# A change to a kernel

A Trainium2 kernel in raw Bass. Each change is traced through the code before it is run; then its result is given, and at the end why.

## The inputs

The reference program's inputs, by name, type and shape:

~~~text
x: float32 [8, 1024, 128]
adj: int32 [1024, 1024]
L0_gnn_Wq: float32 [128, 128]
L0_gnn_bq: float32 [128]
L0_gnn_Wk: float32 [128, 128]
L0_gnn_bk: float32 [128]
L0_gnn_Wv: float32 [128, 128]
L0_gnn_bv: float32 [128]
L0_gnn_Wo: float32 [128, 128]
L0_gnn_bo: float32 [128]
L0_gnn_gamma: float32 [128]
L0_gnn_beta: float32 [128]
L0_ffn_gate_w: float32 [128, 8]
L0_ffn_gate_b: float32 [8]
L0_ffn_W1: float32 [8, 128, 256]
L0_ffn_b1: float32 [8, 256]
L0_ffn_W2: float32 [8, 256, 128]
L0_ffn_b2: float32 [8, 128]
~~~

## The kernel

This version passes the check below. Parts that the changes do not touch are left out, as marked.

~~~python
from contextlib import ExitStack
import concourse.bass as bass
from concourse import mybir
ALU = mybir.AluOpType
ACT = mybir.ActivationFunctionType
AX = mybir.AxisListType
F32 = mybir.dt.float32
F16 = mybir.dt.float16
BF16 = mybir.dt.bfloat16
I32 = mybir.dt.int32
U32 = mybir.dt.uint32
P = 128
WSCALE = 256.0
QKSCALE = 64.0
EPS = 1e-5
LIMIT = 10.0
RSQRT_MAGIC = float(0x5F3759DF - 0x400000)
NEWTON = 3
STAT_STEPS = 7 + 3 * NEWTON
def gnn_moe(nc, x, adj, Wq, bq, Wk, bk, Wv, bv, Wo, bo, gamma, beta, gate_w, gate_b, W1, b1, W2, b2, out):
    NB, N, D = x.shape
    T = N // P
    HEADS, DH = 4, 32
    E, _, HID = W1.shape
    KH = HID // P
    HALF = N // 2
    TH = T // 2
    STEPS = 2 * T
    STACKS = 8
    GROUP = 8
    TAIL = 4
    RING = 12
    SPREADS = 8
    DEPTH = 2
    LAG = 13
    SHUFFLED = 2
    PAIRS = E * (E - 1) // 2
    CAP = NB * N
    DUMMY = PAIRS * CAP
    ROW = D + 5
    SHIFT, RSTD, SHARES, TOKEN = D, D + 1, D + 2, D + 4
    BLOCKS = (NB - 1) * N // P + PAIRS - 1
    SET = 2 * T
    DENSE = NB // 2
    GATED = (range(0, 2), range(2, 4), range(5, 7), range(7, 8))
    TURNED = (0, 1, 2, 3, 5, DENSE, 6, 7)
    SOONER = TURNED[0:2]
    SETS = len(GATED)
    AHEAD = 8
    ROWS = 12
    COPIES = 8
    TWOS = [range(i, min(i + 2, BLOCKS)) for i in range(0, BLOCKS, 2)]
    assert D == P and HEADS * DH == D and N == 1024 and HALF == 512 and KH == 2 and E == 8
    QSCALE = float(DH) ** -0.5
    SCORE = QKSCALE * QKSCALE
    ctx = ExitStack()
    with ctx:
        def sb(name, shape, dt):
            return ctx.enter_context(nc.sbuf_tensor(name, shape, dt))
        def sem(name):
            return ctx.enter_context(nc.semaphore(name))
# ... lines 62 to 68 left out
        earlier = sb("earlier", [P, P], BF16)
# ... lines 70 to 103 left out
        def prob_at(s, u):
            r = s % 4
            part = w_mem[2 * r + u][:, :] if r < 2 else prob_ring[:, (2 * (r - 2) + u) * 2 * HALF:(2 * (r - 2) + u + 1) * 2 * HALF]
            return part.rearrange("p (h n) -> p h n", h=2)
        def mask_at(t):
            return prob_ring[:, t * HALF:(t + 1) * HALF].bitcast(BF16).rearrange("p (k q) -> p k q", k=T)
# ... lines 110 to 137 left out
        TILES = NB * T
# ... lines 139 to 148 left out
        region, before, amount, offset, start, column, steps = [take(1) for _ in range(7)]
# ... lines 150 to 172 left out
        def w1_slot(u):
            return (qk_hi, qk_lo)[u % COPIES // 4][:, u % 4, :]
        blk_hi, blk_lo = [v[:, :, :].rearrange("p a n -> p (a n)").rearrange("p (r n) -> p r n", r=AHEAD)
                          for v in (xT_hi, xT_lo)]
        score_ps = ctx.enter_context(nc.psum_tensor("score_ps", [P, 4, HALF], F32))
        sum_ps = ctx.enter_context(nc.psum_tensor("sum_ps", [P, 2, HALF], F32))
        side_ps = ctx.enter_context(nc.psum_tensor("side_ps", [P, 2, HALF], F32))
        den_ps = side_ps[:, 1, 0:HALF // 2]
        qk_dram = nc.dram_tensor("qk_dram", (4, P, N), F16, kind="Internal").ap()
        rinv_dram = nc.dram_tensor("rinv_dram", (2, P, HALF // 2), F32, kind="Internal").ap()
        b2_dram = nc.dram_tensor("b2_dram", (2, E * E, 2 * P), F16, kind="Internal").ap()
        rows_dram = nc.dram_tensor("rows_dram", (DUMMY + P, ROW), F32, kind="Internal").ap()
        def side(i):
            return side_ps[:, i, :]
        def x2T_at(c):
            return x2T_mem[c % 4 // 2][:, c % 2, :]
        def turned_at(c):
            return score_ps[:, c if c < 4 else 0, :]
        def logits_at(g):
            return side(0) if g == 0 else score_ps[:, 2, HALF // 2:HALF] if g is None else score_ps[:, 2, :]
        def turn_no(b):
            return 2 * TURNED.index(b)
        def all_z(k):
            return score_ps[:, 1 + 2 * k, :]
        def all_y(u):
            return (sum_ps[:, 1, :], side(1))[u % 2].rearrange("p (t d) -> p t d", t=TH)
        def all_kept(u):
            return rspread[:, u % SPREADS, :].rearrange("p (t d) -> p t d", t=TH)
        def table_at(i):
            return score_ps[:, 2 * i, :]
        def side_tiles(i):
            return side_ps[:, i, :].rearrange("p (t d) -> p t d", t=TH)
# ... lines 205 to 207 left out
        adj_loaded = [sem(f"adj_loaded{t}") for t in range(T)]
        ffn_w_loaded = sem("ffn_w_loaded")
        w1_loaded = sem("w1_loaded")
        all_hi_ready = sem("all_hi_ready")
# ... lines 212 to 218 left out
        all_y_done = sem("all_y_done")
        all_y_kept = sem("all_y_kept")
        all_added = sem("all_added")
        all_stored = sem("all_stored")
# ... lines 223 to 302 left out
        blk_turned = sem("blk_turned")
# ... lines 304 to 312 left out
        LAST = NB - 1
        SIZES = [GROUP] * (LAST * STEPS // GROUP) + [TAIL] * (STEPS // TAIL)
        STARTS = [sum(SIZES[:G]) for G in range(len(SIZES) + 1)]
        def group_of(g):
            G = [STARTS[G] <= g < STARTS[G + 1] for G in range(len(SIZES))].index(True)
            return G, g - STARTS[G]
        SPREAD_BY = (7, 8, 8, 11, 13, 15, 17, 18, 19, 20, 21, 22, 23, 24, 25, 26)
        CHUNK_BY = (5, 6, 7, 8, 10, 11, 13, 14, 16, 18, 19, 20, 21, 22, 23, 24)
# ... lines 321 to 325 left out
        STORED = (LAST * STEPS) // GROUP + T // TAIL
        def loaded(g):
            return g < STEPS * LAST + T and group_of(g)[1] >= SHUFFLED
        def shuffles_by(g):
            return sum(not loaded(n) for n in range(g + 1))
        CONSTS = 5 + 2 + GROUP + TAIL + 1
        MORE_CONSTS = E + (E - 2) + 6
        GATE_OPS = 27
        TABLE_OPS = 29
        BATCHES = (range(0, 1), range(1, 2), range(2, NB - 4), range(NB - 4, NB))
        EARLY = 4
        def wait(eng, s, value):
            if not isinstance(value, int) or value > 0:
                eng.wait_ge(s, value)
        def batches(body):
            for b in range(NB):
                body(b)
        def stacks_of(i):
            return ((qstack, (0, 0, 1, 1)), (kstack, (0, 1, 0, 1)))[i]
        out_rows = out.rearrange("b n d -> (b n) d")
        def x1_tiles(b):
            return x1_rows(b)[:, :, 0:D]
        def x1_rows(first, end=None):
            end = first + 1 if end is None else end
            return x1[:, first:end, :].rearrange("p b (t c) -> p (b t) c", c=ROW)
        block = ctx.enter_context(nc.Block())
        @block.sync
        def _(sp):
            def load_x(i):
                first, end = BATCHES[i].start, BATCHES[i].stop
                sp.dma_start(x1_rows(first, end)[:, :, 0:D],
                             x[first:end].rearrange("b (t p) d -> p (b t) d", p=P)).then_inc(x_loaded[i], 16)
# ... lines 358 to 423 left out
            for k in range(KH):
                sp.dma_start(w2_k[k][:, :].rearrange("p (e d) -> p e d", e=E),
                             W2.rearrange("e (k p) d -> k p e d", p=P)[k]).then_inc(ffn_w_loaded, 16)
            sp.wait_ge(res_ready, 2 * LAST)
            sp.dma_start(b2_raw, b2).then_inc(ffn_w_loaded, 16)
            sp.wait_ge(b2_ready, 1)
            for e in range(2):
# ... lines 431 to 442 left out
            def load_places(c):
                last = min(4 * c + 4, BLOCKS)
                sp.load(places[c % 2][0:2 * (last - 4 * c)], row_table[0:1, 8 * c:2 * last])
# ... lines 446 to 450 left out
            def load_b2(i):
                pair_at = sp.snap(places[i // 4 % 2][2 * (i % 4) + 1], min_val=0, max_val=E * E - 1)
                sp.dma_start(b2_ring[0:2, i % AHEAD, :],
                             b2_dram[:, bass.ds(pair_at, 1), :].rearrange("i o d -> i (o d)")).then_inc(b2_loaded[i % AHEAD], 16)
# ... lines 455 to 626 left out
        def _(act):
# ... lines 628 to 648 left out
            def post_y(n, tiles):
                if tiles[0] == 0:
                    act.wait_ge(shift2_ready, n + 1)
                for t in tiles:
                    ins = act.activation(res[:, n % 2, t, :], res[:, n % 2, t, :], ACT.Identity,
                                         bias=shift2[:, n % 2, t:t + 1], scale=rstd2[:, n % 2, t:t + 1])
                if tiles[-1] == TH - 1:
                    ins.then_inc(y_ready, 1)
            def xT_high(bb, c, bank=0):
                act.wait_ge(xT_done, 2 * bb + c + 1)
                act.activation(xT_hi[:, c, :], side(bank), ACT.Copy).then_inc(xT_hi_ready, 1)
# ... lines 660 to 714 left out
                    if first and EARLY + 2 * s < T:
                        limit_copy(EARLY + 2 * s)
                        limit_copy(EARLY + 2 * s + 1)
                    if s > DEPTH:
                        ctx_copy(b, s - DEPTH - 1)
                    elif not first:
                        ctx_copy(b - 1, s - DEPTH - 1 + STEPS)
                    if not last:
                        if s - first in (1, 2):
                            xT_high(b + 1, s - first - 1)
                        if s - first in (3, 4, 5, 6):
                            qk_high(b + 1, s - first - 3)
                        if s in (10, 11):
                            v_copy(b + 1, 1 - par, s - 10)
                    exp(b, s, 1)
                    if not last:
                        if s - first in (6, 8):
                            store_parts(b + 1, (s - first - 6) // 2)
                    if s == 0 and not first and not last:
                        prep_xn(b + 1, range(TH, T))
                    if s in (1, 2) and first:
                        prep_xn(b + 1, range((s - 1) * TH, s * TH))
                    if s == STEPS - 1 and b + 2 < NB:
                        prep_xn(b + 2, range(TH))
                    if s == 3 and not first and not second:
                        post_y(2 * b - 3, range(TH))
                    if s in (12, 13) and not first and not last:
                        post_y(2 * b - 2, (range(0, 2), range(2, TH))[s - 12])
                    if s in (8, 9, 10, 11) and last:
                        n = s - 8
                        x2(SOONER[n // 2], range(n % 2 * TH, n % 2 * TH + TH))
            batches(body)
            def x2T_copy(c):
                act.wait_ge(x2T_done, c + 1)
                if c == 0:
                    act.wait_ge(parts_stored[0], 32 * NB)
                    act.wait_ge(parts_stored[1], 32 * NB)
                wait(act, gate_done, c - 3)
                half = c - turn_no(DENSE)
                if half in (0, 1):
                    act.activation(xT_hi[:, half, :], turned_at(c), ACT.Copy).then_inc(all_hi_ready, 1)
                if half in (4, 5):
                    act.wait_ge(all_lo_ready, half - 3)
                act.activation(x2T_at(c), turned_at(c), ACT.Copy).then_inc(x2T_ready, 1)
            def gate_exponent(g):
                act.wait_ge(gate_dve, GATE_OPS * g + 3)
                own = z[:, 0:T * len(GATED[g]), :]
                act.activation(own, own, ACT.Exp).then_inc(gate_exp, 1)
            def all_exponent():
                act.wait_ge(all_gate, 3)
                own = all_share[:, :, :]
                act.activation(own, own, ACT.Exp).then_inc(all_exp, 1)
            def w1_high(k):
                if k == 0:
                    act.wait_ge(w1_loaded, 16 * KH)
                    act.wait_ge(ctx_done, STEPS * NB - 1)
                    act.wait_ge(den_added, STEPS * NB - 1)
                act.activation(w1_split[:, :, 0, k, :], w1_raw[k][:, :].rearrange("p (e n) -> p e n", e=E), ACT.Copy,
                               scale=WSCALE).then_inc(w1_hi_ready, 1)
            def turned(b):
                x2T_copy(turn_no(b))
                x2T_copy(turn_no(b) + 1)
            def all_gelu(u):
                wait(act, all_y_done, u - 1)
                for k in range(KH):
                    act.wait_ge(all_z_done, KH * u + k + 1)
                    act.activation(all_hid[:, u % 2, k, :], all_z(k), ACT.Gelu, bias=vec[:, k, u % E:u % E + 1],
                                   scale=1.0 / WSCALE).then_inc(all_gelu_done, 1)
            def all_out(u):
                act.wait_ge(all_y_done, u + 1)
                if u == 0:
                    act.wait_ge(chunk_added, STEPS * NB)
                wait(act, all_added, TH * (u - SPREADS + 1))
                act.activation(all_kept(u), all_y(u), ACT.Copy).then_inc(all_y_kept, 1)
            ctx_copy(LAST, STEPS - 3)
            turned(0)
            post_y(2 * LAST - 2, range(TH))
            ctx_copy(LAST, STEPS - 2)
            turned(1)
            gate_exponent(0)
            ctx_copy(LAST, STEPS - 1)
            x2(2, range(T))
            turned(2)
            x2(3, range(T))
            post_y(2 * LAST - 1, range(TH))
            turned(3)
            w1_high(0)
            w1_high(1)
            gate_exponent(1)
            x2(5, range(T))
            turned(5)
            x2(DENSE, range(T))
            turned(DENSE)
            x2(6, range(T))
            all_gelu(0)
            turned(6)
            all_gelu(1)
            all_out(0)
            gate_exponent(2)
            all_exponent()
            post_y(2 * LAST, range(TH))
            post_y(2 * LAST + 1, range(TH))
            for u in range(2, 6):
                all_gelu(u)
                all_out(u - 1)
            for half in range(2):
                x2(7, range(half * TH, half * TH + TH))
                all_gelu(6 + half)
                all_out(5 + half)
            turned(7)
            all_gelu(8)
            all_out(7)
            gate_exponent(3)
            for u in range(9, 2 * E):
                all_gelu(u)
                all_out(u - 1)
            all_out(2 * E - 1)
            def blk_high(j):
                r, n = TWOS[j].start % AHEAD, len(TWOS[j])
                act.wait_ge(blk_turned, j + 1)
                wait(act, z_done, 2 * (TWOS[j].stop - AHEAD))
                act.activation(blk_hi[:, r:r + n, :], side_tiles(j % 2)[:, 0:n, :], ACT.Copy).then_inc(blk_hi_ready, 1)
            experts = [[act.alloc_register(f"expert_{j}_{n}") for n in range(8)] for j in range(2)]
            def load_experts(c):
                last = min(4 * c + 4, BLOCKS)
                act.load(experts[c % 2][0:2 * (last - 4 * c)], act_table[0:1, 8 * c:2 * last])
            def gelu(i, e):
                u = 2 * i + e
                no = act.snap(experts[i // 4 % 2][2 * (i % 4) + e], min_val=0, max_val=E - 1)
                act.wait_ge(z_done, u + 1)
                wait(act, y_done, 2 * (i - 4) + e + 1)
                for k in range(KH):
                    ins = act.activation(hid[:, i % 4, e, k, :], score_ps[:, u % 4, k * P:k * P + P], ACT.Gelu,
                                         bias=vec[:, k, bass.ds(no, 1)], scale=1.0 / WSCALE)
                ins.then_inc(gelu_done, 1)
            act.wait_ge(table_ready, 2)
            load_experts(0)
            for j in range(2):
                blk_high(j)
            for j in range(len(TWOS)):
                if j % 2 == 0 and TWOS[j].start + 4 < BLOCKS:
                    load_experts(j // 2 + 1)
                for i in TWOS[j]:
                    gelu(i, 0)
                    gelu(i, 1)
                if j + 2 < len(TWOS):
                    blk_high(j + 2)
        @block.vector
        def _(dve):
            def rsqrt(part, bb, n, st, mean, sq, var_, y, shift, step, done):
                at = STAT_STEPS * bb
                if part == 0:
                    dve.wait_ge(step, at + 1)
                    dve.tensor_tensor(mean[:, 0:n], st[:, 0:n, 1], st[:, 0:n, 4], ALU.add)
                    dve.tensor_tensor(var_[:, 0:n], st[:, 0:n, 2], st[:, 0:n, 5], ALU.add)
                    dve.tensor_tensor(sq[:, 0:n], st[:, 0:n, 1], st[:, 0:n, 4], ALU.subtract).then_inc(step, 1)
                    dve.wait_ge(step, at + 2)
                    dve.tensor_tensor(sq[:, 0:n], sq[:, 0:n], sq[:, 0:n], ALU.mult).then_inc(step, 1)
                    dve.tensor_scalar(mean[:, 0:n], mean[:, 0:n], -0.5, None, ALU.mult)
                if part == 1:
                    dve.wait_ge(step, at + 3)
                    dve.scalar_tensor_tensor(out=var_[:, 0:n], in0=sq[:, 0:n], scalar=D / 4.0, in1=var_[:, 0:n],
                                             op0=ALU.mult, op1=ALU.add).then_inc(step, 1)
                    dve.wait_ge(step, at + 4)
                    dve.tensor_scalar(var_[:, 0:n], var_[:, 0:n], 0.5 / D, 0.5 * EPS, ALU.mult, ALU.add).then_inc(step, 1)
                if part == 2:
                    dve.wait_ge(step, at + 5)
                    dve.tensor_scalar(y[:, 0:n].bitcast(I32), var_[:, 0:n].bitcast(I32), 1, None,
                                      ALU.logical_shift_right).then_inc(step, 1)
                    dve.wait_ge(step, at + 6)
                    dve.tensor_scalar(y[:, 0:n].bitcast(I32), y[:, 0:n].bitcast(I32), -1.0, RSQRT_MAGIC,
                                      ALU.mult, ALU.add).then_inc(step, 1)
                if part >= 3:
                    i = part - 3
                    dve.wait_ge(step, at + 7 + 3 * i)
                    dve.tensor_tensor(sq[:, 0:n], y[:, 0:n], y[:, 0:n], ALU.mult).then_inc(step, 1)
                    dve.wait_ge(step, at + 8 + 3 * i)
                    dve.scalar_tensor_tensor(out=sq[:, 0:n], in0=sq[:, 0:n], scalar=-1.0, in1=var_[:, 0:n],
                                             op0=ALU.mult, op1=ALU.mult).then_inc(step, 1)
                    dve.wait_ge(step, at + 9 + 3 * i)
                    dve.scalar_tensor_tensor(out=y[:, 0:n], in0=sq[:, 0:n], scalar=1.5, in1=y[:, 0:n],
                                             op0=ALU.add, op1=ALU.mult).then_inc(step, 1)
                    if i == NEWTON - 1:
                        dve.wait_ge(step, at + STAT_STEPS)
                        dve.tensor_tensor(shift[:, 0:n], mean[:, 0:n], y[:, 0:n], ALU.mult).then_inc(done, 1)
            def batches_at(i):
                return BATCHES[3].start if i == 3 else 0
            def prep_stats(i, batches):
                dve.wait_ge(x_loaded[i], 16)
                for bb in batches:
                    for t in range(T):
                        ins = dve.bn_stats(stats[:, (bb - batches_at(i)) * T + t, :], x1_tiles(bb)[:, t, :])
                    ins.then_inc(norm_step, 1)
            def prep_moments(i, batches):
                for bb in batches:
                    dve.wait_ge(norm_step, STAT_STEPS + bb)
                    for t in range(T):
                        ins = dve.bn_aggr(x1_rows(bb)[:, t, SHIFT:SHIFT + 2], stats[:, (bb - batches_at(i)) * T + t, :])
                if batches[-1] == BATCHES[i][-1]:
                    ins.then_inc(moments_ready, 1)
            def prep_rsqrt():
                for part in range(6):
                    rsqrt(part, 0, T, stats[:, 0:T, :], mean, msq, var_e, rstd, shift, norm_step, shift_ready)
            def xT_low(bb, c, bank=0):
                dve.wait_ge(xT_hi_ready, 2 * bb + c + 1)
                dve.tensor_tensor(xT_lo[:, c, :], side(bank), xT_hi[:, c, :], ALU.subtract).then_inc(xT_lo_ready, 1)
            def qk_low(bb, i, bank=0):
                dve.wait_ge(qk_hi_ready, 4 * bb + i + 1)
                dve.scalar_tensor_tensor(out=qk_lo[:, i, :], in0=side(bank), scalar=qk_bias[:, i // 2:i // 2 + 1],
                                         in1=qk_hi[:, i, :], op0=ALU.add, op1=ALU.subtract).then_inc(qk_lo_ready, 1)
            def copy_consts():
                dve.wait_ge(consts_made, MORE_CONSTS - 1)
                dve.tensor_copy(token_no[:], xn[:, 2, 0, 0:TILES].bitcast(I32)).then_inc(zeros_made, 1)
                dve.tensor_copy(pair_no[:], xn[:, 2, 1, 0:PAIRS].bitcast(I32)).then_inc(zeros_made, 1)
                dve.tensor_copy(lane[:], xn[:, 2, 2, 0:1].bitcast(I32)).then_inc(zeros_made, 1)
# ... lines 930 to 939 left out
            def invert(G):
                dve.wait_ge(den_added, STARTS[G + 1])
                wait(dve, rinv_stored, 16 * min(G, STORED))
                wait(dve, rspread_ready, shuffles_by(STARTS[G] - 1) if G else 0)
                dve.reciprocal(rinv[:], den_ps).then_inc(rinv_ready, 1)
            def spread(b, s):
                g = STEPS * b + s
                G, j = group_of(g)
                if j == 0:
                    dve.wait_ge(rinv_ready, G + 1)
                wait(dve, chunk_added, g - SPREADS + 1)
                for c in range(2):
                    ins = dve.stream_shuffle(rspread[:, s % SPREADS, c * (HALF // 2):(c + 1) * (HALF // 2)], rinv[:],
                                             [2 * j + c] * DH)
                ins.then_inc(rspread_ready, 1)
# ... lines 955 to 1010 left out
            def stats_of(b):
                gate_stats(b, 0)
                gate_stats(b, 1)
                gate_moments(b)
# ... lines 1015 to 1063 left out
            def per_tile(v, n):
                return v[:, 0:n].rearrange("p (t o) -> p t o", o=1).to_broadcast([P, n, E])
            def per_expert(v, n):
                return v[:, :].rearrange("p (o e) -> p o e", o=1).to_broadcast([P, n, E])
            def gate_logits(g):
                at, n = GATE_OPS * g, T * len(GATED[g])
                own, largest = z[:, 0:n, :], total[:, 0:n]
                dve.wait_ge(gate_done, turn_no(GATED[g][-1]) + 2)
                dve.tensor_tensor(own, logits_at(g)[:, 0:n * E].rearrange("p (t e) -> p t e", e=E),
                                  per_expert(gate_b_bc, n), ALU.add).then_inc(gate_dve, 1)
                dve.wait_ge(gate_dve, at + 1)
                dve.tensor_reduce(largest, own, AX.X, ALU.max).then_inc(gate_dve, 1)
                dve.wait_ge(gate_dve, at + 2)
                dve.tensor_tensor(own, own, per_tile(total, n), ALU.subtract).then_inc(gate_dve, 1)
# ... lines 1078 to 1087 left out
            def gate_choice(g):
                at, n = GATE_OPS * g, T * len(GATED[g])
                exps, probs, others = z[:, 0:n, :], prob[:, 0:n, :], rest[:, 0:n, :]
                first, second, lower, higher, kept, swapped, three, pairs = [
                    v[:, 0:n] for v in (rank1, rank2, low, high, keep, swap, tri, pair)]
                dve.wait_ge(gate_exp, g + 1)
                dve.tensor_reduce(total[:, 0:n], exps, AX.X, ALU.add).then_inc(gate_dve, 1)
                dve.wait_ge(gate_dve, at + 4)
                dve.reciprocal(total[:, 0:n], total[:, 0:n]).then_inc(gate_dve, 1)
                dve.wait_ge(gate_dve, at + 5)
                dve.tensor_tensor(probs, exps, per_tile(total, n), ALU.mult).then_inc(gate_dve, 1)
                dve.wait_ge(gate_dve, at + 6)
                top(gate_dve, at + 6, n, probs, best, rank1)
                dve.tensor_tensor(others, per_expert(rank, n), per_tile(rank1, n), ALU.is_equal).then_inc(gate_dve, 1)
                dve.wait_ge(gate_dve, at + 11)
                dve.scalar_tensor_tensor(out=others, in0=others, scalar=-2.0, in1=probs, op0=ALU.mult,
                                         op1=ALU.add).then_inc(gate_dve, 1)
                dve.wait_ge(gate_dve, at + 12)
                top(gate_dve, at + 12, n, others, next_best, rank2)
                dve.tensor_tensor(lower, first, second, ALU.max)
                dve.tensor_tensor(higher, first, second, ALU.min)
                dve.tensor_tensor(kept, first, second, ALU.is_gt).then_inc(gate_dve, 1)
                dve.wait_ge(gate_dve, at + 17)
                dve.scalar_tensor_tensor(out=three, in0=lower, scalar=-3.0, in1=lower, op0=ALU.add, op1=ALU.mult)
                dve.tensor_scalar(swapped, kept, -1.0, 1.0, ALU.mult, ALU.add).then_inc(gate_dve, 1)
                dve.wait_ge(gate_dve, at + 18)
                wait(dve, slot_ready, g)
                dve.scalar_tensor_tensor(out=pairs, in0=three, scalar=0.5, in1=higher, op0=ALU.mult,
                                         op1=ALU.add).then_inc(gate_dve, 1)
                dve.wait_ge(gate_dve, at + 19)
                if g == 0:
                    dve.wait_ge(zeros_made, 5)
                wait(dve, prefix_done, g)
                dve.tensor_tensor(chosen[:, SET - n:SET, :], pair_no[:, :].rearrange("p (o r) -> p o r", o=1).to_broadcast([P, n, PAIRS]),
                                  pairs.rearrange("p (t o) -> p t o", o=1).to_broadcast([P, n, PAIRS]),
                                  ALU.is_equal).then_inc(gate_dve, 1)
                for v, (value, which) in enumerate(((best, kept), (next_best, swapped), (best, swapped), (next_best, kept))):
                    ins = dve.scalar_tensor_tensor(out=share[v][:, 0:n], in0=value[:, 0:n], scalar=1.0, in1=which, op0=ALU.mult,
                                                   op1=ALU.mult)
                ins.then_inc(gate_dve, 1)
                dve.wait_ge(gate_dve, at + 21)
                rows = x1_rows(GATED[g].start, GATED[g].stop)
                for v in range(2):
                    ins = dve.tensor_tensor(rows[:, :, SHARES + v], share[2 * v][:, 0:n], share[2 * v + 1][:, 0:n], ALU.add)
                ins.then_inc(shares_ready, 1)
            def gate_slots(g):
                at, n = GATE_OPS * g + 21, T * len(GATED[g])
                before_this = sum_ps[:, 0, 0:(SET + 1) * PAIRS].rearrange("p (t r) -> p t r", r=PAIRS)
                places, rows, pairs = place[:, 0:n, :], at_row[:, 0:n], pair[:, 0:n]
                dve.wait_ge(prefix_done, g + 1)
                dve.tensor_tensor(places, before_this[:, SET - n:SET, :],
                                  count.rearrange("p (o r) -> p o r", o=1).to_broadcast([P, n, PAIRS]),
                                  ALU.add).then_inc(gate_dve, 1)
                dve.wait_ge(gate_dve, at + 1)
                dve.tensor_tensor(count, before_this[:, SET, :], count, ALU.add).then_inc(gate_dve, 1)
                dve.tensor_tensor(places, places, chosen[:, SET - n:SET, :], ALU.mult).then_inc(gate_dve, 1)
                dve.wait_ge(gate_dve, at + 3)
                dve.tensor_reduce(rows, places, AX.X, ALU.add).then_inc(gate_dve, 1)
                dve.wait_ge(gate_dve, at + 4)
                dve.scalar_tensor_tensor(out=rows, in0=pairs, scalar=float(CAP), in1=rows, op0=ALU.mult,
                                         op1=ALU.add).then_inc(gate_dve, 1)
                dve.wait_ge(gate_dve, at + 5)
                dve.tensor_copy(slot[:, T * GATED[g].start:T * GATED[g].stop], rows).then_inc(gate_dve, 1)
                dve.wait_ge(gate_dve, at + 6)
                dve.tensor_copy(rows, pairs).then_inc(slot_ready, 1)
# ... lines 1153 to 1183 left out
            def all_low(half):
                c = turn_no(DENSE) + half
                dve.wait_ge(x2T_ready, c + 1)
                dve.wait_ge(all_hi_ready, half + 1)
                dve.tensor_tensor(xT_lo[:, half, :], x2T_at(c), xT_hi[:, half, :], ALU.subtract).then_inc(all_lo_ready, 1)
            def all_combine(units):
                for u in units:
                    half, e = u // E, u % E
                    dve.wait_ge(all_y_kept, u + 1)
                    if u == 0:
                        dve.wait_ge(all_shares, 1)
                    for t in range(TH):
                        if e:
                            dve.wait_ge(all_added, TH * (u - 1) + t + 1)
                        row = x1_tiles(DENSE)[:, half * TH + t, :]
                        dve.scalar_tensor_tensor(out=row, in0=all_kept(u)[:, t, :], scalar=all_share[:, half * TH + t, e:e + 1],
                                                 in1=row, op0=ALU.mult, op1=ALU.add).then_inc(all_added, 1)
            def w1_low(k):
                dve.wait_ge(w1_hi_ready, k + 1)
                dve.scalar_tensor_tensor(out=w1_split[:, :, 1, k, :], in0=w1_raw[k][:, :].rearrange("p (e n) -> p e n", e=E),
                                         scalar=WSCALE, in1=w1_split[:, :, 0, k, :], op0=ALU.mult,
                                         op1=ALU.subtract).then_inc(w1_split_ready, 1)
            def b2_parts():
                dve.tensor_scalar(b2_split[:, 0, :], b2_raw, WSCALE, None, ALU.mult).then_inc(b2_step, 1)
                dve.wait_ge(b2_step, 1)
                dve.scalar_tensor_tensor(out=b2_split[:, 1, :], in0=b2_raw, scalar=WSCALE, in1=b2_split[:, 0, :], op0=ALU.mult,
                                         op1=ALU.subtract).then_inc(b2_ready, 1)
            def table():
                def step(k):
                    dve.wait_ge(table_step, k)
                def summed(v, n):
                    return v[:, 16 - n:16 - n + PAIRS]
# ... lines 1216 to 1271 left out
                dve.tensor_scalar(pair_row, rows[:, 0, :], float(E), None, ALU.mult).then_inc(table_step, 1)
                dve.tensor_scalar(row_table.rearrange("p (n e) -> p e n", e=2)[:, 0, :], rows[:, 2, :], 1.0, None, ALU.mult)
                step(25)
                dve.scalar_tensor_tensor(out=row_table.rearrange("p (n e) -> p e n", e=2)[:, 1, :], in0=rows[:, 1, :], scalar=1.0,
                                         in1=pair_row, op0=ALU.mult, op1=ALU.add)
                for e in range(2):
                    dve.tensor_scalar(pe_table.rearrange("p (n e) -> p e n", e=2)[:, e, :], rows[:, e, :], float(P), None, ALU.mult)
                for e in range(2):
                    ins = dve.tensor_scalar(act_table.rearrange("p (n e) -> p e n", e=2)[:, e, :], rows[:, e, :], 1.0, None,
                                            ALU.mult)
                ins.then_inc(table_ready, 2)
                dve.wait_ge(valid_spread, 1)
                dve.tensor_scalar(barred, table_at(1)[:, 2 * P:3 * P], lane[:, 0:1], None,
                                  ALU.is_le).then_inc(table_step, 1)
                step(26)
                dve.scalar_tensor_tensor(out=barred, in0=table_at(1)[:, P:2 * P], scalar=lane[:, 0:1], in1=barred, op0=ALU.is_gt,
                                         op1=ALU.add).then_inc(table_step, 1)
                step(27)
                dve.tensor_scalar(barred, barred, float(2 * CAP), None, ALU.mult).then_inc(table_ready, 1)
            def blk_norm(i):
                row = blk[:, i % ROWS, :]
                dve.wait_ge(blk_loaded[i % ROWS], 16 * (i // ROWS + 1))
                wait(dve, blk_turned, (i - AHEAD) // 2 + 1)
                dve.tensor_scalar(blk_x2[:, i % AHEAD, :], row[:, 0:D], row[:, RSTD:RSTD + 1], row[:, SHIFT:SHIFT + 1], ALU.mult,
                                  ALU.add).then_inc(blk_normed, 1)
            def blk_low(j):
                r, n = TWOS[j].start % AHEAD, len(TWOS[j])
                dve.wait_ge(blk_hi_ready, j + 1)
                wait(dve, z_done, 2 * (TWOS[j].stop - AHEAD))
                dve.tensor_tensor(blk_lo[:, r:r + n, :], side_tiles(j % 2)[:, 0:n, :], blk_hi[:, r:r + n, :],
                                  ALU.subtract).then_inc(blk_lo_ready, 1)
            experts = [[dve.alloc_register(f"expert_{j}_{n}") for n in range(8)] for j in range(2)]
            def load_experts(c):
                last = min(4 * c + 4, BLOCKS)
                dve.load(experts[c % 2][0:2 * (last - 4 * c)], pe_table[0:1, 8 * c:2 * last])
            def w1_copy(i, e):
                u = 2 * i + e
                at = dve.snap(experts[i // 4 % 2][2 * (i % 4) + e], min_val=0, max_val=(E - 1) * P)
                wait(dve, z_done, u - COPIES + 1)
                dve.tensor_copy(w1_slot(u), w1_parts[:, bass.ds(4 * at, 4 * P)]).then_inc(w1_copied, 1)
            def aim(j):
                first, end, n = TWOS[j].start, TWOS[j].stop, len(TWOS[j])
                for i in TWOS[j]:
                    dve.wait_ge(blk_loaded[i % ROWS], 16 * (i // ROWS + 1))
                    wait(dve, stored[i % AHEAD], 16 * (i // AHEAD))
                dve.scalar_tensor_tensor(out=target[:, first % AHEAD:first % AHEAD + n],
                                         in0=blk[:, first % ROWS:first % ROWS + n, TOKEN],
                                         scalar=float(CAP - 1), in1=barred[:, first:end], op0=ALU.min,
                                         op1=ALU.max).then_inc(target_ready, n)
            def combine(i):
                row = blk[:, i % ROWS, :]
                dve.wait_ge(y_done, 2 * i + 2)
                dve.scalar_tensor_tensor(out=stage[:, i % AHEAD, :], in0=sum_ps[:, i % 2, 0:P], scalar=row[:, SHARES:SHARES + 1],
                                         in1=row[:, 0:D], op0=ALU.mult, op1=ALU.add).then_inc(half_done, 1)
                dve.wait_ge(half_done, i + 1)
                dve.scalar_tensor_tensor(out=stage[:, i % AHEAD, :], in0=sum_ps[:, i % 2, P:2 * P],
                                         scalar=row[:, SHARES + 1:SHARES + 2], in1=stage[:, i % AHEAD, :], op0=ALU.mult,
                                         op1=ALU.add).then_inc(rows_ready, 1)
            def late_context(s):
                return ctx_sb[:, (STEPS * LAST + s) % RING, :]
            def late_products(steps):
                for s in steps:
                    dve.wait_ge(ctx_copied, STEPS * LAST + s + 1)
                    dve.wait_ge(rspread_ready, shuffles_by(STEPS * LAST + s))
                    dve.tensor_tensor(late_context(s), late_context(s), rspread[:, s % SPREADS, :], ALU.mult).then_inc(tail_step, 1)
            def late_sums():
                total = late_context(T)
                for k in range(1, T):
                    dve.wait_ge(tail_step, T + k - 1)
                    last = k == T - 1
                    if last:
                        dve.wait_ge(chunk_added, STEPS * LAST + T)
                        dve.wait_ge(wo_done, 2 * LAST)
                    ins = dve.tensor_tensor(ctxT[:, 1, :] if last else total, total, late_context(T + k), ALU.add)
                    ins.then_inc(chunk_added if last else tail_step, T if last else 1)
            def last_final(half):
                n = 2 * LAST + half
                dve.wait_ge(x_beta_ready, NB)
                dve.wait_ge(y_ready, n + 1)
                dve.wait_ge(x1_ready, n + 1)
                dve.tensor_tensor(res[:, half, :, :], res[:, half, :, :], rows_bc[:, 1:2, :].to_broadcast([P, TH, P]),
                                  ALU.mult).then_inc(y_scaled, 1)
                dve.wait_ge(y_scaled, n + 1)
                x1_half = x1_tiles(LAST)[:, half * TH:half * TH + TH, :]
                dve.tensor_tensor(x1_half, res[:, half, :, :], x1_half, ALU.add).then_inc(x1_ready, 1)
            spread(LAST, STEPS - TAIL - 2)
            spread(LAST, STEPS - TAIL - 1)
            dve.wait_ge(exp_done, 2 * STEPS * NB)
            dve.wait_ge(rows_begun, 16 * (PAIRS + 1))
            dve.memset(chosen[:, SET, :], 0.0).then_inc(zeros_made, 1)
            dve.memset(count, 0.0).then_inc(zeros_made, 1)
            for v in (needs, ends_a, ends_b):
                dve.memset(v[:, 0:16], 0.0)
            dve.tensor_copy(x1_rows(0, NB)[:, :, TOKEN], token_no[:])
            stats_of(5)
            gate_logits(0)
            gate_choice(0)
            late_products(range(T, T + TAIL))
            gate_slots(0)
            stats_of(6)
            gate_logits(1)
            gate_choice(1)
            invert(len(SIZES) - 1)
            w1_low(0)
            w1_low(1)
            gate_slots(1)
            all_low(0)
            all_low(1)
            dve.wait_ge(ffn_w_loaded, 16 * (KH + 1))
            b2_parts()
            for j in range(TAIL):
                spread(LAST, STEPS - TAIL + j)
            late_products(range(T + TAIL, STEPS))
            late_sums()
            post_res(LAST, 0)
            post_stats(2 * LAST)
            post_moments(2 * LAST)
            post_res(LAST, 1)
            post_stats(2 * LAST + 1)
            post_moments(2 * LAST + 1)
            gate_logits(2)
            all_logits()
            gate_choice(2)
            last_final(0)
            last_final(1)
            gate_slots(2)
            stats_of(7)
            all_choice()
            all_combine(range(0, 4))
            gate_logits(3)
            gate_choice(3)
            all_combine(range(4, 6))
            gate_slots(3)
            dve.wait_ge(wo_done, 2 * NB)
            dve.memset(ctxT[:, :, :], 0.0).then_inc(b2_cleared, 1)
            table()
            dve.wait_ge(table_ready, 3)
            dve.wait_ge(w1_split_ready, KH)
            all_combine(range(6, 2 * E))
            load_experts(0)
            for i in range(4):
                w1_copy(i, 0)
                w1_copy(i, 1)
            for j in range(3):
                for i in TWOS[j]:
                    blk_norm(i)
            for j in range(2):
                blk_low(j)
            for j in range(len(TWOS)):
                if j + 3 < len(TWOS):
                    for i in TWOS[j + 3]:
                        blk_norm(i)
                if j + 2 < len(TWOS):
                    if j % 2 == 0:
                        load_experts(j // 2 + 1)
                    for i in TWOS[j + 2]:
                        w1_copy(i, 0)
                        w1_copy(i, 1)
                    blk_low(j + 2)
                aim(j)
                for i in TWOS[j]:
                    combine(i)
        @block.tensor
        def _(pe):
            def turn(dst, src, idn):
                return pe.transpose(dst, src, idn)
            def three(dst, a_hi, a_lo, b_hi, b_lo):
                pe.matmul(dst, a_hi, b_hi, start=True, stop=False)
                pe.matmul(dst, a_hi, b_lo, start=False, stop=False)
                return pe.matmul(dst, a_lo, b_hi, start=False, stop=True)
            pe.wait_ge(consts_ready, 5 + 2)
            pe.wait_ge(w_loaded, 16 * 8)
            for i in range(4):
                ins = turn(side_tiles(0)[:, i, :], wqkvo_raw[:, i, :], ident[:])
            ins.then_inc(w_turned, 1)
            pe.matmul(side(1)[:, 0:E * KH + 3], vec_raw, ident[0:E * KH + 3, 0:E * KH + 3],
                      start=True, stop=True).then_inc(w_turned, 1)
            def xT(bb, c, bank=0):
                pe.wait_ge(xn_ready, 2 * bb + c + 1)
                for t in range(TH):
                    ins = turn(side_tiles(bank)[:, t, :], xn[:, bb % 3, c * TH + t, :], ident[:])
                ins.then_inc(xT_done, 1)
            def qk_proj(bb, i, bank=0):
                c = i % 2
                pe.wait_ge(xT_lo_ready, 2 * bb + c + 1)
                three(side(bank), wqkv_hi[:, i // 2, :], wqkv_lo[:, i // 2, :], xT_hi[:, c, :],
                      xT_lo[:, c, :]).then_inc(qk_proj_done, 1)
            def v_proj(bb, c, bank=0):
                for t in range(TH):
                    ins = three(side_tiles(bank)[:, t, :], xT_hi[:, c, t * P:t * P + P], xT_lo[:, c, t * P:t * P + P],
                                wqkv_hi[:, 2, :], wqkv_lo[:, 2, :])
                ins.then_inc(v_proj_done, 1)
            def scores(b, par, s, u):
                k, half = s % T, s // T
                if b == 0 and s == 0 and u == 0:
                    pe.wait_ge(stacked_half, 16 * STACKS)
                if (s == T // 2 if b == 0 else s == 0) and u == 0:
                    pe.wait_ge(stacked, 16 * STACKS * (b + 1))
                wait(pe, clip_done, 2 * STEPS * b + 2 * s + u - 1)
                for h in (2 * u, 2 * u + 1):
                    ins = pe.matmul(score_ps[:, h, :], kstack[:, par, h, k * P:k * P + P],
                                    qstack[:, par, h, half * HALF:half * HALF + HALF], start=True, stop=True)
                ins.then_inc(qk_done, 1)
            def contexts(b, par, s):
                k, g = s % T, STEPS * b + s
                if s == 0:
                    pe.wait_ge(v_ready, 2 * b + 2)
                pe.wait_ge(exp_done, 2 * g + 2)
                wait(pe, ctx_copied, g - 1)
                for h in range(HEADS):
                    head = slice(DH * h, DH * h + DH)
                    ins = pe.matmul(sum_ps[head, s % 2, :], v_sb[:, par, k, head], prob_at(s, h // 2)[:, h % 2, :],
                                    start=True, stop=True, tile_position=(0, DH * h))
                ins.then_inc(ctx_done, 1)
            def denominators(b, s):
                G, j = group_of(STEPS * b + s)
                columns = gather if SIZES[G] == GROUP else gather_last
                if b == 0 and s == 0:
                    pe.wait_ge(consts_ready, CONSTS)
                if j == 0:
                    wait(pe, rinv_ready, G)
                pe.wait_ge(exp_done, 2 * (STEPS * b + s) + 2)
                for c in range(2):
                    for h in range(HEADS):
                        ins = pe.matmul(den_ps[DH * h:DH * h + DH, :], columns[:, j, 1 - c:DH + 1 - c],
                                        prob_at(s, h // 2)[:, h % 2, c * (HALF // 2):(c + 1) * (HALF // 2)],
                                        start=(j == 0 and c == 0), stop=(j == SIZES[G] - 1 and c == 1),
                                        tile_position=(0, DH * h))
                ins.then_inc(den_added, 1)
            def wo(n):
                pe.matmul(side_tiles(0), ones_row[:], bo_parts[:, :].rearrange("p (o d) -> p o d", o=1).to_broadcast([P, TH, P]),
                          start=True, stop=False)
                pe.wait_ge(chunk_added, T * (n + 1))
                for t in range(TH):
                    ins = pe.matmul(side_tiles(0)[:, t, :], ctxT[:, n % 2, t * P:t * P + P], woT[:], start=False,
                                    stop=(t == TH - 1))
                ins.then_inc(wo_done, 1)
            pe.wait_ge(w_split, 5)
            pe.wait_ge(w_low, 1)
            for c in range(2):
                xT(0, c, c)
            for i in range(4):
                if i >= 2:
                    pe.wait_ge(qk_lo_ready, i - 1)
                qk_proj(0, i, i % 2)
            for c in range(2):
                pe.wait_ge(qk_lo_ready, 3 + c)
                v_proj(0, c, c)
# ... lines 1520 to 1636 left out
            def turn_table():
# ... lines 1638 to 1644 left out
                ins.then_inc(valid_spread, 1)
            def turn_two(j):
                pe.wait_ge(blk_normed, TWOS[j].stop)
                wait(pe, blk_lo_ready, j - 1)
                for t, i in enumerate(TWOS[j]):
                    ins = turn(side_tiles(j % 2)[:, t, :], blk_x2[:, i % AHEAD, :], ident[:])
                ins.then_inc(blk_turned, 1)
            experts = [[pe.alloc_register(f"expert_{j}_{n}") for n in range(8)] for j in range(2)]
            def load_experts(c):
                last = min(4 * c + 4, BLOCKS)
                pe.load(experts[c % 2][0:2 * (last - 4 * c)], pe_table[0:1, 8 * c:2 * last])
            def hidden(i, e):
                u = 2 * i + e
                if e == 0 and i % 2 == 0:
                    pe.wait_ge(blk_lo_ready, i // 2 + 1)
                pe.wait_ge(w1_copied, u + 1)
                wait(pe, gelu_done, u - 3)
                for k in range(KH):
                    hi, lo = [w1_slot(u)[:, (KH * part + k) * P:(KH * part + k + 1) * P] for part in range(2)]
                    ins = three(score_ps[:, u % 4, k * P:k * P + P], hi, lo, blk_hi[:, i % AHEAD, :], blk_lo[:, i % AHEAD, :])
                ins.then_inc(z_done, 1)
            def weights_at(i, e):
                return pe.snap(experts[i // 4 % 2][2 * (i % 4) + e], min_val=0, max_val=(E - 1) * P)
            def second(i, at, next_at):
                def out_of(e):
                    return sum_ps[:, i % 2, e * P:e * P + P]
                def w2_at(k, at):
                    return w2_k[k][:, bass.ds(at, P)]
                wait(pe, rows_ready, i - 1)
                pe.wait_ge(b2_loaded[i % AHEAD], 16 * (i // AHEAD + 1))
                pe.matmul(sum_ps[:, i % 2, 0:2 * P], unscale[:], b2_ring[:, i % AHEAD, :], start=True, stop=False)
                pe.wait_ge(gelu_done, 2 * i + 1)
                pe.matmul(out_of(0), hid[:, i % 4, 0, 0, :], w2_at(0, at), start=False, stop=False)
                at_1 = weights_at(i, 1)
                pe.matmul(out_of(0), hid[:, i % 4, 0, 1, :], w2_at(1, at), start=False, stop=False).then_inc(y_done, 1)
                pe.wait_ge(gelu_done, 2 * i + 2)
                pe.matmul(out_of(1), hid[:, i % 4, 1, 0, :], w2_at(0, at_1), start=False, stop=False)
                following = next_at()
                pe.matmul(out_of(1), hid[:, i % 4, 1, 1, :], w2_at(1, at_1), start=False, stop=True).then_inc(y_done, 1)
                return following
            def gates(b):
                for half in range(2):
                    turn_x2(turn_no(b) + half)
                for half in range(2):
                    gate(turn_no(b) + half)
            def all_hidden(units):
                for u in units:
                    half, e = u // E, u % E
                    if u == 0:
                        pe.wait_ge(w1_split_ready, KH)
                    if e == 0:
                        pe.wait_ge(all_lo_ready, half + 1)
                    for k in range(KH):
                        wait(pe, all_gelu_done, KH * (u - 1) + k + 1)
                        three(all_z(k), w1_split[:, e, 0, k, :], w1_split[:, e, 1, k, :], xT_hi[:, half, :],
                              xT_lo[:, half, :]).then_inc(all_z_done, 1)
            def all_second(units):
                for u in units:
                    e = u % E
                    if u == 0:
                        pe.wait_ge(rinv_ready, len(SIZES))
                        pe.wait_ge(ctx_copied, STEPS * NB)
                        pe.wait_ge(all_b2_loaded, 16)
                        pe.wait_ge(ffn_w_loaded, 16 * (KH + 1))
                    wait(pe, all_y_kept, u - 1)
                    pe.matmul(all_y(u), unscale[0:2, :], all_b2[:, e, :, :].to_broadcast([2, TH, P]), start=True, stop=False)
                    for k in range(KH):
                        pe.wait_ge(all_gelu_done, KH * u + k + 1)
                        for t in range(TH):
                            ins = pe.matmul(all_y(u)[:, t, :], all_hid[:, u % 2, k, t * P:t * P + P], w2_k[k][:, e * P:e * P + P],
                                            start=False, stop=(k == KH - 1 and t == TH - 1))
                    ins.then_inc(all_y_done, 1)
            def all_experts(first, end):
                for u in range(first, end):
                    if u + 1 < 2 * E:
                        all_hidden([u + 1])
                    all_second([u])
            pe.wait_ge(clip_done, 2 * STEPS * NB)
            turn_x2(0)
            turn_x2(1)
            contexts(LAST, LAST % 2, STEPS - 2)
            denominators(LAST, STEPS - 2)
            turn_x2(2)
            turn_x2(3)
            pe.wait_ge(res_ready, 2 * LAST)
            for c in range(4):
                gate(c)
            contexts(LAST, LAST % 2, STEPS - 1)
            denominators(LAST, STEPS - 1)
            gates(2)
            pe.wait_ge(ctx_copied, STEPS * NB)
            prefix(0)
            gates(3)
            pe.wait_ge(gate_dve, 1)
            wo(2 * LAST)
            gates(5)
            prefix(1)
            gates(DENSE)
            all_hidden([0])
            all_experts(0, 1)
            gates(6)
            pe.wait_ge(res_ready, 2 * LAST + 1)
            wo(2 * LAST + 1)
            all_experts(1, 3)
            prefix(2)
            all_experts(3, 7)
            gates(7)
            all_experts(7, 10)
            prefix(3)
            all_experts(10, 12)
            turn_table()
            all_experts(12, 2 * E)
            pe.wait_ge(table_ready, 3)
            pe.wait_ge(b2_ready, 1)
            load_experts(0)
            at = weights_at(0, 0)
            for j in range(2):
                turn_two(j)
            for i in TWOS[0]:
                hidden(i, 0)
                hidden(i, 1)
            for i in range(BLOCKS):
                j = i // 2
                if i % 2 == 0 and j + 2 < len(TWOS):
                    turn_two(j + 2)
                if i % 2 == 0 and j + 1 < len(TWOS):
                    for n in TWOS[j + 1]:
                        hidden(n, 0)
                        hidden(n, 1)
                def next_at():
                    if i + 1 == BLOCKS:
                        return None
                    if (i + 1) % 4 == 0:
                        load_experts((i + 1) // 4)
                    return weights_at(i + 1, 0)
                at = second(i, at, next_at)
_INS = ["x", "adj", "L0_gnn_Wq", "L0_gnn_bq", "L0_gnn_Wk", "L0_gnn_bk", "L0_gnn_Wv", "L0_gnn_bv", "L0_gnn_Wo",
        "L0_gnn_bo", "L0_gnn_gamma", "L0_gnn_beta", "L0_ffn_gate_w", "L0_ffn_gate_b", "L0_ffn_W1", "L0_ffn_b1",
        "L0_ffn_W2", "L0_ffn_b2"]
def kernel(**inputs):
    import numpy as np
    import concourse.bacc as bacc
    from concourse.bass_utils import run_bass_kernel_spmd
    nc = bacc.Bacc("TRN2", target_bir_lowering=False, num_devices=1)
    arrays, args = {}, []
    for name in _INS:
        a = np.ascontiguousarray(inputs[name])
        arrays[f"in_{name}"] = a
        args.append(nc.dram_tensor(f"in_{name}", a.shape, mybir.dt.from_np(a.dtype), kind="ExternalInput").ap())
    out = nc.dram_tensor("out_x", inputs["x"].shape, F32, kind="ExternalOutput").ap()
    gnn_moe(nc, *args, out)
    r = run_bass_kernel_spmd(nc, [arrays], core_ids=[0])
    return r.results[0]["out_x"]
~~~

## The check

Each version is built for the chip and then run in the instruction-level simulator with its race detector on. The run must end, and the outputs must be finite and agree with the reference within bounds. A version can fail by a data race, a semaphore race, a deadlock, NaN or inf, wrong values, a read of memory that it has not written, or a refusal by the build. The simulator fills memory that was never written with NaN and refuses most reads of bytes that still belong to an earlier tile. The race detector takes semaphore waits and drains, with what follows from them, as order. Queue order serves between TensorE's matmuls and transposes, except in the row-tile case below; on another engine it does not order a compute instruction's write after an earlier compute instruction's read, whatever the distance. It also counts as data races, when nothing orders them, two engines on one PSUM bank and 32-partition quadrant, reads included; two matmuls from different row tiles of one tiling mode into one bank and quadrant; and two Pool instructions in which different Q7 cores both read or both write the same 16 partitions, the cores being counted from each operand's start partition. A wait on an engine's compute instruction covers its earlier compute instructions. Most reads of SBUF or PSUM bytes last written under another tensor's name are refused, padding included.

## Change 1, to the kernel above

~~~diff
--- before.py
+++ after.py
@@ -812,9 +812,13 @@
             all_out(0)
             gate_exponent(2)
             all_exponent()
+            all_gelu(2)
             post_y(2 * LAST, range(TH))
+            all_gelu(3)
             post_y(2 * LAST + 1, range(TH))
-            for u in range(2, 6):
+            all_out(1)
+            all_out(2)
+            for u in range(4, 6):
                 all_gelu(u)
                 all_out(u - 1)
             for half in range(2):
@@ -822,9 +826,9 @@
                 all_gelu(6 + half)
                 all_out(5 + half)
             turned(7)
+            gate_exponent(3)
             all_gelu(8)
             all_out(7)
-            gate_exponent(3)
             for u in range(9, 2 * E):
                 all_gelu(u)
                 all_out(u - 1)
@@ -1369,6 +1373,8 @@
             late_products(range(T, T + TAIL))
             gate_slots(0)
             stats_of(6)
+            dve.wait_ge(ffn_w_loaded, 16 * (KH + 1))
+            b2_parts()
             gate_logits(1)
             gate_choice(1)
             invert(len(SIZES) - 1)
@@ -1377,8 +1383,6 @@
             gate_slots(1)
             all_low(0)
             all_low(1)
-            dve.wait_ge(ffn_w_loaded, 16 * (KH + 1))
-            b2_parts()
             for j in range(TAIL):
                 spread(LAST, STEPS - TAIL + j)
             late_products(range(T + TAIL, STEPS))
@@ -1407,16 +1411,20 @@
             table()
             dve.wait_ge(table_ready, 3)
             dve.wait_ge(w1_split_ready, KH)
-            all_combine(range(6, 2 * E))
+            all_combine(range(6, 2 * E - 2))
             load_experts(0)
+            for j in range(2):
+                for i in TWOS[j]:
+                    blk_norm(i)
             for i in range(4):
                 w1_copy(i, 0)
                 w1_copy(i, 1)
-            for j in range(3):
-                for i in TWOS[j]:
-                    blk_norm(i)
-            for j in range(2):
-                blk_low(j)
+            all_combine(range(2 * E - 2, 2 * E - 1))
+            blk_low(0)
+            all_combine(range(2 * E - 1, 2 * E))
+            for i in TWOS[2]:
+                blk_norm(i)
+            blk_low(1)
             for j in range(len(TWOS)):
                 if j + 3 < len(TWOS):
                     for i in TWOS[j + 3]:
~~~

### Trace

1. The hunks in order.
- ACT, first: `all_gelu(2)` and `all_gelu(3)` move ahead of `post_y(2 * LAST, ...)` and `post_y(2 * LAST + 1, ...)`, and `all_out(1)`, `all_out(2)` follow. Touches `all_hid`, banks `all_z`, `all_y`, semaphores `all_gelu_done`, `all_y_kept`, `y_ready`.
- ACT, second: `gate_exponent(3)` moves ahead of `all_gelu(8)` and `all_out(7)`. Touches `z`, `gate_dve`, `gate_exp`.
- DVE, first and second: the `ffn_w_loaded` wait and `b2_parts()` move from after `all_low(1)` to before `gate_logits(1)`. Touches `b2_raw`, `b2_split`, `b2_step`, `b2_ready`.
- DVE, third: `all_combine` is split into 6..13, 14 and 15; `blk_norm` 0..3 and eight `w1_copy` come after unit 13, `blk_low(0)` after 14, `blk_norm` 4, 5 and `blk_low(1)` after 15. Touches `blk_x2`, `w1_slot`, `blk_lo`, `blk_normed`, `w1_copied`, and through PE the `side_ps` banks.

2. ACT first hunk: can `all_gelu(3)` block ahead of `post_y`? It waits `all_y_done` >= 2 and `all_z_done` >= 7 and 8. PE runs `all_experts(1, 3)`: `all_hidden([2])` waits `all_gelu_done` 3, 4 (unit 1); `all_second([1])` has `wait(pe, all_y_kept, 0)`, no wait; `all_hidden([3])` waits `all_gelu_done` 5, 6, which is `all_gelu(2)`, now earlier. So unit 3's hidden values arrive without `post_y`. PE reaches this point after `wo(2 * LAST + 1)`; DVE's `gate_logits(2)` and `all_logits()` follow `post_res(LAST, 1)`, and ACT already waits for both in `gate_exponent(2)` and `all_exponent()`. `post_res` is left out, but its program position is unchanged.

3. Slots of `all_hid`: `all_gelu(2)` writes slot 0 under `all_y_done` >= 1, `all_gelu(3)` slot 1 under >= 2. `all_out(2)` needs `all_y_done` 3, from `all_second([2])`, which waits `all_y_kept` >= 1, given by `all_out(0)`. `all_second([3])` rewrites unit 1's bank under `all_y_kept` >= 2. No cycle arises. `last_final(0)` and `last_final(1)` still wait `y_ready` 15 and 16, and the `post_y` calls need no later gelu. The body of `post_root` is left out.

4. ACT second hunk: does `gate_exponent(3)` wait on something that needs `all_gelu(8)`? It waits `gate_dve` >= 27*3+3 = 84, from DVE's `gate_logits(3)`, which waits `gate_done` >= 14+2 = 16. `gates(7)` on PE follows `all_experts(3, 7)`, whose last items are `all_hidden([7])` (needs gelu 6) and `all_second([6])` (needs `all_y_kept` 5). ACT has issued `all_out(6)` and `turned(7)` before. DVE before `gate_logits(3)` runs `all_combine(range(0, 4))`, needing `all_y_kept` 4, and `gate_slots(2)`, needing `prefix(2)`, issued on PE before `all_experts(3, 7)`. Nothing there needs unit 8, so this move closes.

5. `b2_parts()`: can `ffn_w_loaded` >= 48 be reached that early? SP has `sp.wait_ge(res_ready, 2 * LAST)` before the `b2_raw` load; PE waits the same value before `gate(0)`, and `gate_logits(0)` (before the new place) waits `gate_done` 4, so that count was reached. SP's earlier waits and the placement of `b2_raw`, `b2_split` and `all_b2` are left out; nothing printed shows a collision or a cycle. `b2_step` keeps its single increment and its wait. This place stays unproved but carries no finding.

6. Last hunk, progress first. `all_out(14)` waits `all_added` >= 4*7 = 28, and `all_out(15)` >= 32, both supplied by units 0..7. `all_combine(13)` needs `all_y_kept` 14, which needs `all_added` 24. `blk_low(0)` waits `blk_hi_ready` 1; ACT's `blk_high(0)` follows `all_out(2 * E - 1)` and waits `blk_turned` 1; PE's `turn_two(0)` waits `blk_normed` 2, issued earlier on DVE. `blk_low(1)` waits `blk_high(1)`, then `turn_two(1)` with `blk_normed` 4. No printed wait needs unit 14 or 15 to be combined first. `load_rows` is left out, so the source of `blk_loaded` is not fully visible.

7. Buffers written earlier. `blk_lo` and `blk_hi` are views of `xT_hi` and `xT_lo`, read by `all_hidden` through unit 15. `blk_high(0)` waits for a PE transpose issued after `all_experts(12, 2 * E)`, so those reads have finished. `blk_low(0)` waits on `blk_high(0)`. `w1_copy` writes the `qk_hi`/`qk_lo` slots, which the printed dense units do not read. These close.

8. Banks on PE after the dense units. `turn_two(j)` writes `side_tiles(j % 2)`, which is `side_ps[:, j % 2, :]`. For j = 1 that is bank `side(1)`. The dense outputs use `all_y(u)` = `(sum_ps[:, 1, :], side(1))[u % 2]`, so unit 15 also lies in `side(1)`. ACT reads it: `act.activation(all_kept(u), all_y(u), ACT.Copy).then_inc(all_y_kept, 1)` in `all_out(15)`. What orders `turn_two(1)` after that read?

9. PE's waits between `all_second([15])` and `turn_two(1)`: `table_ready` 3, `b2_ready` 1, `blk_normed` 2 in `turn_two(0)`, then `blk_normed` 4 and `wait(pe, blk_lo_ready, 0)`, which emits nothing. `all_second([15])` itself waits `all_y_kept` >= 14 only. So the sole candidate is `blk_normed` 4.

10. Before the change, `blk_norm(3)` followed `all_combine(range(6, 2 * E))`, whose unit 15 does `dve.wait_ge(all_y_kept, u + 1)` = 16. Thus `blk_normed` 4 followed the end of `all_out(15)`, and the bank was free. After the change, `blk_norm` 0..3 follow unit 13, whose wait is `all_y_kept` >= 14. The waits for 15 and 16 now sit after those four increments.

11. Could another printed chain supply the order? `blk_norm` waits `blk_loaded[i]`, raised by row loads of the routed batches; unit 15 updates `x1_tiles(DENSE)`, which the printed code shows no routed load consuming. `wait(dve, blk_turned, (i - AHEAD) // 2 + 1)` is negative for i = 3. `table_ready` 3 is raised before `all_combine(range(6, ...))` and even asked for by DVE there. `load_experts(0)` on PE waits for no ACT work. None covers `all_y_kept` 16.

12. A concrete schedule: PE ends `all_second([15])` and raises `all_y_done` to 16. ACT starts the copy of `side(1)`. With DVE past unit 13 and `blk_norm(3)` done, PE runs `turn_two(0)` into `side(0)` and `turn_two(1)` into `side(1)`. ACT's read and PE's write meet on one bank, on all four quadrants. The Trainium skill's PSUM page says two engines on one bank and quadrant at once raise a collision and give wrong data. Queue order on PE covers only PE's own earlier write of that bank.

13. Other banks: `turn_two(0)` uses `side(0)`, not held by dense outputs. `hidden(0, ...)` writes `score_ps` only after `blk_lo_ready` 1, which follows `blk_high(0)` and thus all dense ACT work. `second(1, ...)` uses `sum_ps` bank 1 after gelu waits, likewise later. So `side(1)` is the one exposed bank.

14. Ranking: the ACT moves close and `b2_parts()` rests on unseen placement without a shown fault. The missing order between `all_out(15)`'s read and `turn_two(1)`'s write is visible in printed lines, and the detector reports unordered access whatever the timing. A stall would need an unseen dependence of `load_rows` on the last dense units. The forecast is a data race on `side_ps` bank 1.

Verdict before the run: it fails with a data race (chance of passing: 6 in 100).

### Result

The version failed with a data race.

~~~text
PsumBankConflict: PSUM bank conflict (core 0): Activation READ(side_ps) and the earlier PE WRITE(side_ps) both use PSUM bank 7, partitions 0-31, and nothing orders them: the earlier instruction is PE instruction #2989 and engine Activation is only synchronized with PE instructions through #2985.
Prior Instruction I-16311 :  PE Matmult out=[dt.float32@side_ps_set+640:[[1024, 128], [1, 128]]] in=[dt.float32@ident_set:[[128, 128], [1, 128]], dt.float32@ctx_sb_set+1980:[[6144, 128], [1, 128]]] start_tensor_calc=True stop_tensor_calc=True is_transpose=True tile_size=(128, 128) tile_position=(0, 0)  update:S[blk_turned]++1
Current Instruction I-4727 : ACT Activation wait:S[all_added]>=32 out=[dt.float32@rspread_set+3584:[[4096, 128], [1, 512]]] in=[dt.float32@side_ps_set+512:[[1024, 128], [1, 512]], 0, 1, 0] func=ActivationFunctionType.Copy  update:S[all_y_kept]++1
~~~

## Trying a fix

Steps 8 to 12 found it: the Matmult at side_ps_set+640 with blk_turned++1 is the second tile of turn_two(1); the Activation with all_added>=32 is all_out(15), reading from +512. PE needs all_y_kept 16 before that write, which blk_normed 4 no longer implies.

~~~diff
--- before.py
+++ after.py
@@ -1655,4 +1655,6 @@
                 pe.wait_ge(blk_normed, TWOS[j].stop)
                 wait(pe, blk_lo_ready, j - 1)
+                if j == 1:
+                    pe.wait_ge(all_y_kept, 2 * E)
                 for t, i in enumerate(TWOS[j]):
                     ins = turn(side_tiles(j % 2)[:, t, :], blk_x2[:, i % AHEAD, :], ident[:])
~~~

The sixteenth all_y_kept comes from all_out(15), so the wait puts its read of side(1) before turn_two(1). all_out(15) needs only all_y_done 16 and all_added 32, both supplied without turn_two(1), and blk_high(0) needs only turn_two(0), so no cycle is added. Later turns of that bank follow through blk_lo_ready. The remaining risk is unseen aliasing of blk_x2 or the w1_copy slots with operands of units 14 and 15, now less strictly ordered. Chance of passing: 85 in 100.

The patched version passed the check.

The pass confirms that order between `all_out(15)` and `turn_two(1)` was what the check missed, and no fault shows from the aliasing the forecast feared; the patched version was not run on a chip. It cures the fault with one wait, and gives up only the overlap of `turn_two(1)` with that copy. DVE could instead run `blk_norm(3)` after unit 15. No run tested any hunk alone.

## Why change 1 failed

The deciding rule is in the check and on the Trainium skill's PSUM page: two engines on one bank and quadrant need an order. Before change 1 that order came through DVE: every `blk_norm` followed dense unit 15's wait for `all_y_kept` 16. On a chip the harm comes when the accesses meet: the page gives a collision error and wrong read data. A transpose landing first also overwrites unit 15's output.

The trace in hindsight. Steps 8 to 10 decided it and hold.

One slip, in step 7: "`blk_lo` and `blk_hi` are views of `xT_hi` and `xT_lo`" lists the pairs crosswise; `blk_hi` views `xT_hi` and `blk_lo` views `xT_lo`. Its conclusion stands.

The schedule in step 12 has ACT begin first; the message calls the PE write the earlier one, the other side of the same missing order.

Step 5 rested on unprinted placement of `b2_raw` and `b2_split`, and steps 3 and 6 named `post_root` and `load_rows`, which no printed line defines or calls. The patched version keeps those moves, and they raise no fault in the simulator.

To carry over. When work on one engine is moved ahead of a wait, list what the old position ordered for the other engines, and check that any two engines' accesses to one PSUM bank and quadrant, reads included, are still ordered.
